# A change to a kernel

A Trainium2 kernel in raw Bass. Each change is traced through the code before it is run; then its result is given, and at the end why.

## The inputs

From the reference program:

~~~python
kernel_name = 'mk_xattn_ffn_d1_seqx_r2_6e580a'
~~~

The reference program's inputs, by name, type and shape:

~~~text
x: float32 [4, 2048, 512]
ctx_1024: float32 [4, 154, 512]
L0_xattn_Wq: float32 [512, 512]
L0_xattn_bq: float32 [512]
L0_xattn_Wk: float32 [512, 512]
L0_xattn_bk: float32 [512]
L0_xattn_Wv: float32 [512, 512]
L0_xattn_bv: float32 [512]
L0_xattn_Wo: float32 [512, 512]
L0_xattn_bo: float32 [512]
L0_ffn_w1: float32 [2048, 512]
L0_ffn_conv_w: float32 [2048, 1, 3]
L0_ffn_conv_b: float32 [2048]
L0_ffn_w2: float32 [512, 2048]
~~~

## The kernel

This version passes the check below. Parts that the changes do not touch are left out, as marked.

~~~python
from contextlib import ExitStack
import concourse.bass as bass
from concourse import mybir
ALU = mybir.AluOpType
ACT = mybir.ActivationFunctionType
AX = mybir.AxisListType
F32 = mybir.dt.float32
F16 = mybir.dt.float16
F8 = mybir.dt.float8e4
P = 128
HALF = 1536.0
ROUND = 1.5 * 2.0 ** 23
WS = 256.0
MASKED = -60000.0
EPS = 1e-5
QMAX = 127.0
def build(nc, x, ctx_in, Wq, bq, Wk, bk, Wv, bv, Wo, bo, w1, conv_w, conv_b, w2, out):
    NBATCH, L, D = x.shape
# ... lines 19 to 21 left out
    NG = D // P
# ... lines 23 to 25 left out
    CT = CH // P
    TB = 512
    TT = TB // P
    BPB = L // TB
    NB = NBATCH * BPB
# ... lines 31 to 34 left out
    PAIR = 2 * S
# ... lines 36 to 44 left out
    def at(t, per, k):
        return t * per + k
    with ExitStack() as ctx:
        def sb(name, shape, dt):
            return ctx.enter_context(nc.sbuf_tensor(name, shape, dt))
# ... lines 50 to 59 left out
        mhalf = sb("mhalf", [P, TT], F32)
# ... lines 61 to 74 left out
        xr = sb("xr", [P, 4, TT, D], F32)
# ... lines 76 to 80 left out
        osb = sb("osb", [P, NG, TB], F32)
# ... lines 82 to 96 left out
        nw1 = sb("nw1", [P, 4, TT], F32)
        nb1 = sb("nb1", [P, TT], F32)
        st2 = sb("st2", [P, TT, 6], F32)
        mv2 = sb("mv2", [P, TT, 2], F32)
# ... lines 101 to 106 stand in the diff
        negmT = sb("negmT", [H, TB], F16)
        ps = ctx.enter_context(nc.psum_tensor("ps", [P, 8, 512], F32))
        A = [ps[:, i, :] for i in range(6)]
# ... lines 110 to 115 stand in the diff
            return ps[:, 2 + 2 * (g % 2):4 + 2 * (g % 2), 0:2 * J * HV].rearrange("p u (e x) -> p u e x", x=HV)
        NF = NBATCH * (BPB - 1)
        N3 = 3 * NF
        xnf = xn[:].rearrange("p i d -> p (i d)")
        fxr = osb[0:N3, 0, :]
        fx2 = osb[0:NF, 1, :]
        fxq = osb[0:N3, 2, :].bitcast(F16)[:, 0:D]
        fxT = osb[:, 3, :].bitcast(F16)[:, 0:KT * N3].rearrange("p (k t) -> p k t", k=KT)
# ... lines 124 to 133 left out
        def halves(bank, n):
            return bank.bitcast(F16)[:, 0:n]
        def xq_half(k):
            return A[4 + k // 2].bitcast(F16)[:, (k % 2) * TB:(k % 2 + 1) * TB]
        def hc(c):
            return h[:, c // 2, :, c % 2]
        def hq(c):
            return hqb[:, c, :]
        def hlq(i):
            return osb[:, i, :].bitcast(F16)[:, 0:2 * D:2]
# ... lines 144 to 211 left out
        op_ok = sem("op_ok")
        x2_ok = sem("x2_ok")
        ln2 = sem("ln2")
        pw2 = sem("pw2")
        xq_ok = sem("xq_ok")
# ... lines 217 to 221 left out
        fx_out = [sem("fx_out_even"), sem("fx_out_odd")]
# ... lines 223 to 239 left out
        r2c = sem("r2c")
        u_ok = sem("u_ok")
        v_ok = sem("v_ok")
        hq_ok = sem("hq_ok")
        y_ok = sem("y_ok")
        out_ok = sem("out_ok")
# ... lines 246 to 250 left out
        class Share:
            def __init__(self, pool, pool_last):
                self.tiles = {True: pool, False: pool_last}
            def pool(self, s):
                return self.tiles[not isinstance(s, int) or s < NB]
            def dve(self, s):
                return tuple(c for c in range(CT) if c not in self.pool(s))
            def done(self, s, c):
                of_slot = self.pool if c in self.pool(s) else self.dve
                here = of_slot(s).index(c) + 1
                if isinstance(s, int) and s >= NB:
                    return (NB - 1) * len(of_slot(0)) + here
# ... lines 263 to 269 stand in the diff
        def slots(eng, slot):
            for s in range(-1, BPB - 1):
                slot(s, s % BPB, s // BPB)
            with eng.Fori(0, NBATCH - 1) as b:
                for j in range(BPB):
                    slot(b * BPB + (BPB - 1 + j), (BPB - 1 + j) % BPB, None, b)
            for s in range(NB - 1, NB + 2):
                slot(s, s % BPB, s // BPB)
        def s_is(s, n):
            return isinstance(s, int) and s == n
        def stages(s):
            if isinstance(s, int):
                return s + 1 < NB, 0 <= s < NB, 1 <= s <= NB, 2 <= s
            return True, True, True, True
        @block.sync
        def _(sp):
# ... lines 286 to 290 left out
            for i, b in enumerate((bq, bo, bk, bv)):
                sp.dma_start(osb[0:1, i, :], b.rearrange("(a d) -> a d", a=1)).then_inc(brow_in, 16)
# ... lines 293 to 336 left out
            def slot(s, m, b_static, b=None):
                do_q, do_a, do_f, do_m = stages(s)
# ... lines 339 to 370 left out
                if do_a:
                    sp.wait_ge(x2_ok, at(s, TT, TT))
                    sp.dma_start(fx_d[bass.ds(3 * s, 2), :], xr[P - 2:P, m, TT - 1, :]).then_inc(fx_out[m % 2], 16)
                    sp.dma_start(fx_d[3 * NB:3 * NB + 1, :] if s_is(s, 0) else fx_d[bass.ds(3 * s - 1, 1), :],
                                 xr[0:1, m, 0, :]).then_inc(fx_out[m % 2], 16)
                if s_is(s, NB):
                    for q in fx_out:
                        sp.wait_ge(q, 16 * NB)
                    sp.wait_ge(xqt_ok, KT * NB)
# ... lines 380 to 383 left out
                if s_is(s, NB + 1):
                    sp.wait_ge(stored, 16 * (NB - 1))
# ... lines 386 to 389 left out
                    for i in range(TT):
                        sp.wait_ge(out_ok, at(s, 4, i + 1 - 8))
                        sp.dma_start(of[(s - 2) * TB + i * P:(s - 2) * TB + (i + 1) * P, :],
                                     xr[:, (m + 2) % 4, i, :]).then_inc(stored, 16)
                elif do_m:
                    sp.wait_ge(out_ok, at(s, 4, 4 - 8))
                    sp.dma_start(of[bass.ds((s - 2) * TB, TB), :].rearrange("(i p) d -> p i d", p=P),
                                 xr[:, (m + 2) % 4]).then_inc(stored, 16)
# ... lines 398 to 406 left out
            sp.wait_ge(stored, 16 * (NB - 1) + 16 * NBATCH + 16 * TT)
        @block.gpsimd
        def _(pool):
            gp = nc.gpsimd
            gp.memset(identf[:], 0.0).then_inc(const_ok, 1)
            gp.memset(identh[:], 0.0).then_inc(const_ok, 1)
            gp.memset(onesf[:], 1.0).then_inc(const_ok, 1)
            gp.memset(va[:], 1.0).then_inc(const_ok, 1)
            gp.memset(maskq[:], 0.0).then_inc(const_ok, 1)
            gp.memset(maskk[:], 0.0).then_inc(const_ok, 1)
            gp.memset(maskt[:], 0.0).then_inc(const_ok, 1)
            gp.memset(negh[:], -HALF).then_inc(const_ok, 1)
            gp.memset(onesh[:], 1.0).then_inc(const_ok, 1)
            gp.memset(mhalf[:], -0.5).then_inc(const_ok, 1)
            gp.memset(kB[:], 0.0).then_inc(const_ok, 1)
            gp.memset(vt[:], 0.0).then_inc(const_ok, 1)
            gp.memset(kst[:], 0.0).then_inc(const_ok, 1)
            gp.memset(gall[:], 0.0).then_inc(const_ok, 1)
# ... lines 425 to 444 left out
            for j in range(J):
                gp.memset(vt[j * HD:j * HD + S1, :, j * HV + HD:(j + 1) * HV], 1.0).then_inc(const_ok, 1)
                one_by_one()
            gp.memset(kst[3 * HD:3 * HD + 1, :, 0:S], 1.0).then_inc(const_ok, 1)
            one_by_one()
            def slot(s, m, b_static, b=None):
                do_q, do_a, do_f, do_m = stages(s)
                for c in range(CT):
                    if do_q and c == 5:
                        pool.wait_ge(ln1, at(s, 7, 10))
                        gp.tensor_tensor(nw1[:, 1, :], nw1[:, 0, :], mhalf[:], ALU.pow).then_inc(pw1, 1)
                    if s_is(s, NB) and c == 1:
                        pool.wait_ge(fx_dve, 3)
                        gp.tensor_tensor(fnw[:, 1:2], fnw[:, 0:1], mhalf[0:N3, 0:1], ALU.pow).then_inc(fx_pw, 1)
                    if do_f and c in TAP.pool(s):
                        pool.wait_ge(c1_ok, at(s, CT, c + 1 - CT))
                        right = g[:, c % 4, 2:TB + 2]
                        gp.tensor_tensor(right, right, cw[:, c, 2:3].to_broadcast([P, TB]), ALU.mult).then_inc(c2m_ok, 1)
                        pool.wait_ge(c2m_ok, TAP.done(s, c))
                        gp.tensor_tensor(hc(c), hc(c), right, ALU.add).then_inc(c2p_ok, 1)
# ... lines 465 to 478 stand in the diff
            mm, tp = nc.tensor.matmul, nc.tensor.transpose
            pe.wait_ge(const_ok, CONSTS)
            def split_products(bank, terms, **kw):
                n = len(terms)
                for i, (a, b_) in enumerate(terms):
                    r = mm(bank, a, b_, start=i == 0, stop=i == n - 1, **kw)
# ... lines 485 to 508 left out
            def w_sums(w):
                pe.wait_ge(w_step, 9 * w + 2)
                mm(F[w][:, 0:1], onesf[:], mw[:, w, 0:1], start=True, stop=True).then_inc(w_sum, 1)
            def w_turn(w, c):
# ... lines 513 to 516 left out
                bank = halves(F[c % 2], 512)
# ... lines 518 to 536 left out
            for k in range(NG):
                for half in range(2):
# ... lines 539 to 544 left out
                    split_products(A[2 + n % 2][:, 0:PAIR], terms).then_inc(su_kv, 1)
# ... lines 546 to 564 left out
            def slot(s, m, b_static, b=None):
                do_q, do_a, do_f, do_m = stages(s)
# ... lines 567 to 570 left out
                def score(i):
                    gi, j = divmod(i, J + 1)
                    bank = A[i % 2]
# ... lines 574 to 612 left out
                def carry(bank):
                    mm(bank[:, 0:2], negh[:], onesh[:, 0:2], start=True, stop=True)
                def mm1(c):
                    if c == 0:
                        pe.wait_ge(src, at(s, 1, 0))
                        if s_is(s, 1):
# ... lines 619 to 628 stand in the diff
                    r.then_inc(h1_ok, 1)
                def fix_turn():
                    pe.wait_ge(fx_act, 1)
                    for k in range(KT):
                        r = tp(halves(A[0], KT * N3)[:, k * N3:(k + 1) * N3], fxq[:, k * P:(k + 1) * P], identh[0:N3, 0:N3])
                    r.then_inc(fx_pe, 1)
                    mm(A[1][:, 0:N3], fq[:, 0:1].to_broadcast([N3, P]), identf[0:N3, 0:N3], start=True, stop=True).then_inc(fx_pe, 1)
                def fix_mm1():
                    pe.wait_ge(fx_act, 2)
                    for c in range(CT):
                        for k in range(KT):
                            r = mm(A[2 + c // 8][:, (c % 8) * N3:(c % 8 + 1) * N3], w1T[:, k, c * P:(c + 1) * P], fxT[:, k, :],
                                   start=k == 0, stop=k == KT - 1)
                    r.then_inc(fx_pe, 1)
                def fix_turn_pm():
                    pe.wait_ge(fx_dve, 19)
                    tp(A[0][0:NF, 0:P], fpm, identf[:]).then_inc(fx_pe, 1)
                def fix_scales():
                    pe.wait_ge(fx_dve, 24)
                    mm(A[1][:, 0:NF], fm2[:, 3:4].to_broadcast([NF, P]), identf[0:NF, 0:NF], start=True, stop=True).then_inc(fx_pe, 1)
# ... lines 649 to 654 left out
                def turn_x(ks):
                    for k in ks:
# ... lines 657 to 662 left out
                        for i in range(TT):
                            r = tp(A[k][:, i * P:(i + 1) * P], xn[:, i, k * P:(k + 1) * P], identf[:])
                        r.then_inc(xt_ok, 1)
                def project_q(k):
# ... lines 667 to 672 left out
                    split_products(A[k], terms).then_inc(q_ok, 1)
                def turn_o():
                    pe.wait_ge(at_ok, at(s, NG, NG))
                    for k in range(NG):
                        if k == 2 and do_f:
                            pe.wait_ge(g_ok, at(s, 2 * CT + 1, -1))
                        for t in range(TT):
                            r = tp(OT[k][:, t * P:(t + 1) * P], osb[:, k, t * P:(t + 1) * P], identf[:])
                        r.then_inc(ot_ok, 1)
# ... lines 682 to 690 stand in the diff
                        mm(bank, onesh[0:2, 0:P], brow[:, 1, :], start=False, stop=True).then_inc(op_ok, 1)
                def query_scores(i, k):
                    mq = (m + 1) % BPB
                    n = i * NG + k
# ... lines 695 to 702 left out
                    for half in range(2):
                        bank = A[2 * (n % 2) + half][:, 0:PAIR]
                        r = mm(bank, qhl[:, 0, k, i * P:(i + 1) * P], kB[:, k, half * PAIR:(half + 1) * PAIR],
                               start=True, stop=not masked)
                        if masked:
                            r = mm(bank, identh[:], maskq[:, i].unsqueeze(1).to_broadcast([P, 2, S]), start=False, stop=True)
                    r.then_inc(sq_ok, 1)
                def turn_maxima():
                    pe.wait_ge(mx_ok, at(s, 16, 32))
                    bank = halves(A[0], TB)
                    for i in range(TT):
                        r = tp(bank[0:H, i * P:(i + 1) * P], negm[:, i, :], identh[:])
                    r.then_inc(mt_ok, 1)
                def turn_xq():
# ... lines 717 to 722 stand in the diff
                        r.then_inc(xqt_ok, 1)
                def spread_row():
                    if do_q:
                        pe.wait_ge(mx_ok, at(s, 16, 32))
                    pe.wait_ge(dgs_ok, at(s, 1, 1))
                    for i in range(TT):
                        r = mm(A[1][:, i * P:(i + 1) * P], qm1[:, 0, i:i + 1].to_broadcast([P, P]), identf[:], start=True, stop=True)
# ... lines 730 to 735 stand in the diff
                def spread_scales():
                    pe.wait_ge(fm, at(s, 5, 0))
                    for i in range(TT):
                        r = mm(F[0][:, i * P:(i + 1) * P], qm2[:, 3, i:i + 1].to_broadcast([P, P]), identf[:], start=True, stop=True)
                    r.then_inc(r2_ok, 1)
                def mm2(i):
# ... lines 742 to 752 stand in the diff
                            pe.wait_ge(out_ok, at(s, 4, i - 1 - 8))
                        elif s_is(s, NB + 1):
                            pe.wait_ge(out_ok, at(s, 4, i + 3 - 12))
                    mm(bank, negh[0:1, :], csum2[:], start=True, stop=False)
                    for c in range(CT):
                        r = mm(bank, hq(c)[:, i * P:(i + 1) * P], w2T[:, c, :], start=False, stop=c == CT - 1)
                    r.then_inc(y_ok, 1)
                for c in range(CT):
                    if do_f and c != LASTU + 2:
# ... lines 762 to 774 left out
                    if s_is(s, NB) and c in (3, 5, 7, 9):
                        mm2((c - 3) // 2)
                    if s_is(s, NB) and c == 6:
                        fix_turn()
                    if s_is(s, NB) and c == 8:
                        fix_mm1()
                    if s_is(s, NB) and c == LASTU + 1:
                        fix_turn_pm()
                    if s_is(s, NB) and c == CT - 1:
# ... lines 784 to 792 left out
                    if do_a and k == 1:
                        turn_o()
                if s_is(s, -1):
                    for k in range(CT):
# ... lines 797 to 825 stand in the diff
                if s_is(s, 0):
# ... lines 827 to 834 stand in the diff
                    spread_row()
            slot(-1, BPB - 1, -1)
            slot(0, 0, 0)
            slot(1, 1, 0)
# ... lines 839 to 842 left out
            for s in range(NB - 1, NB + 2):
                slot(s, s % BPB, s // BPB)
        @block.scalar
        def _(act):
            def copy(o, i, **kw):
                return nc.scalar.activation(o, i, ACT.Copy, **kw)
            n = 0
            for k in range(KT):
                for half in range(2):
                    act.wait_ge(su_tp, n + 1)
                    copy(ctxT[:, 0, k, half * PAIR:(half + 1) * PAIR], TURN[n % 4][:, 0:PAIR]).then_inc(su_hi, 1)
                    n += 1
            for WT in (WkT, WvT, WqT, WoT):
                for k in range(KT):
                    act.wait_ge(su_tp, n + 1)
                    copy(WT[:, 0, k, :], TURN[n % 4][:, :], scale=WS).then_inc(su_hi, 1)
                    n += 1
            n = 0
            for k in range(NG):
                for half in range(2):
# ... lines 863 to 866 left out
                    copy(khl[:, o:o + PAIR], A[2 + n % 2][:, 0:PAIR], scale=HD ** -0.5 / WS).then_inc(su_kvh, 1)
# ... lines 868 to 879 left out
            def slot(s, m, b_static, b=None):
                do_q, do_a, do_f, do_m = stages(s)
                def exp(i):
# ... lines 883 to 885 left out
                    nc.scalar.activation(pexp[:, i % 3, :], A[i % 2], ACT.Exp).then_inc(e_ok, 1)
                def tap0(c):
# ... lines 888 to 891 left out
                    nc.scalar.activation(hc(c), g[:, c % 4, 0:TB], ACT.Identity, bias=cb[:, c:c + 1],
                                         scale=cw[:, c, 0:1]).then_inc(c0_ok, 1)
                def silu(c):
                    act.wait_ge(c2p_ok if c in TAP.pool(s) else c2_ok, TAP.done(s, c))
                    nc.scalar.activation(hc(c), hc(c), ACT.Silu).then_inc(si_ok, 1)
                def r2_copy():
                    act.wait_ge(r2_ok, at(s, 1, 0))
                    copy(r2[:], F[0]).then_inc(r2c, 1)
                def rounded(c):
                    if c == 0 and do_m:
# ... lines 902 to 907 stand in the diff
                    if first:
                        pass
                    elif do_a:
                        act.wait_ge(xt_ok, at(s, KT, KT))
                        if not s_is(s, 0):
                            act.wait_ge(op_ok, at(s, TT, 0))
# ... lines 914 to 916 left out
                    for i in range(first, first + 2):
                        nc.scalar.activation(xn[:, i, :], xr[:, (m + 1) % 4, i, :], ACT.Identity, bias=nb1[:, i:i + 1],
                                             scale=nw1[:, 2, i:i + 1]).then_inc(xn_ok, 1)
                def x_high(k):
# ... lines 921 to 923 left out
                    copy(hl[:, 0, k, :], A[k]).then_inc(xth, 1)
                def q_high(k):
# ... lines 926 to 928 left out
                    copy(qhl[:, 0, k, :], A[k], scale=1.0 / WS).then_inc(qh_ok, 1)
                def at_high(k):
                    act.wait_ge(ot_ok, at(s, NG, k + 1))
                    copy(ah(k), OT[k]).then_inc(ah_ok, 1)
                for c in range(CT + 1):
                    if s_is(s, NB) and c == 5:
                        act.wait_ge(fx_dve, 12)
                        nc.scalar.activation(fxq, fxr, ACT.Copy, bias=HALF, scale=fq[:, 3:4]).then_inc(fx_act, 1)
                    if s_is(s, NB) and c == 6:
                        act.wait_ge(fx_pe, 2)
                        copy(fxT.rearrange("p k t -> p (k t)"), halves(A[0], KT * N3)).then_inc(fx_act, 1)
                        copy(fsr, A[1][:, 0:N3]).then_inc(fx_act, 1)
                    if s_is(s, NB) and c == 11:
                        act.wait_ge(fx_dve, 18)
                        nc.scalar.activation(fh, fh, ACT.Silu).then_inc(fx_act, 1)
# ... lines 944 to 949 stand in the diff
                        normalise1(2 * (c - 10))
                    if do_q and c == LASTU + 1:
                        for k in range(KT):
                            x_high(k)
                    if do_f and do_a and c > LASTU:
                        for k in SILUS[c - LASTU - 1]:
                            silu(k)
                    if do_f and not do_a and c >= 4:
                        silu(c - 4)
                if do_f:
# ... lines 960 to 964 left out
                if do_f:
                    for k in range(CT - 3, CT):
                        silu(k)
                if s_is(s, NB):
                    act.wait_ge(fx_dve, 25)
                    copy(fhq, fh, bias=HALF).then_inc(fx_act, 1)
                if do_q:
                    for k in range(NG):
# ... lines 973 to 984 stand in the diff
                if do_q:
                    act.wait_ge(mt_ok, at(s, 1, 2))
                    if do_a:
                        act.wait_ge(m_in, at(s, 16, 16))
                    copy(negmT[:], halves(A[0], TB)[0:H, :]).then_inc(mtc, 1)
# ... lines 990 to 998 stand in the diff
            ve = nc.vector
            dve.wait_ge(const_ok, CONSTS)
            dve.wait_ge(brow_in, 64)
            bl = hqb[0:1, 0:4, :]
            ve.tensor_scalar(osb[0:1, :, :], osb[0:1, :, :], WS, None, ALU.mult).then_inc(bias_ok, 1)
            dve.wait_ge(bias_ok, 1)
            for a, row in ((0, brow), (2, kvrow)):
                r = ve.tensor_copy(row[0:1, :, :], osb[0:1, a:a + 2, :])
            r.then_inc(bias_ok, 1)
            dve.wait_ge(bias_ok, 2)
            for a, row in ((0, brow), (2, kvrow)):
                r = ve.tensor_tensor(bl[:, a:a + 2], osb[0:1, a:a + 2, :], row[0:1, :, :], ALU.subtract)
            r.then_inc(bias_ok, 1)
            n = 0
            for k in range(KT):
                for half in range(2):
                    dve.wait_ge(su_hi, n + 1)
                    o = slice(half * PAIR, (half + 1) * PAIR)
                    ve.tensor_tensor(ctxT[:, 1, k, o], TURN[n % 4][:, 0:PAIR], ctxT[:, 0, k, o], ALU.subtract).then_inc(su_lo, 1)
                    n += 1
            for WT in (WkT, WvT, WqT, WoT):
                for k in range(KT):
                    dve.wait_ge(su_hi, n + 1)
                    ve.scalar_tensor_tensor(out=WT[:, 1, k, :], in0=TURN[n % 4][:, :], scalar=WS, in1=WT[:, 0, k, :],
                                            op0=ALU.mult, op1=ALU.subtract).then_inc(su_lo, 1)
                    n += 1
            n = 0
            for k in range(NG):
                for half in range(2):
                    dve.wait_ge(su_kvh, n + 1)
                    o = (k % 2) * 2 * SK + half * PAIR
                    ve.scalar_tensor_tensor(out=khl[:, o + SK:o + SK + PAIR], in0=A[2 + n % 2][:, 0:PAIR],
                                            scalar=HD ** -0.5 / WS, in1=khl[:, o:o + PAIR],
                                            op0=ALU.mult, op1=ALU.subtract).then_inc(su_kvl, 1)
                    n += 1
            def w_mean(w):
                dve.wait_ge(w_nat, 64 * (w + 1))
                ve.tensor_reduce(wsum[:], stage.rearrange("p (c k) -> p c k", k=D), AX.X, ALU.add,
                                 apply_absolute_value=True).then_inc(w_step, 1)
                dve.wait_ge(w_step, 9 * w + 1)
                ve.tensor_reduce(mw[:, w, 0:1], wsum[:], AX.X, ALU.add).then_inc(w_step, 1)
            def w_quant(w):
# ... lines 1041 to 1044 left out
                ve.tensor_scalar(mw[:, w, 1:2], F[w][:, 0:1], 1.0 / (CH * D), EPS, ALU.mult, ALU.max).then_inc(w_step, 1)
                dve.wait_ge(w_step, k0 + 3)
                ve.reciprocal(mw[:, w, 2:3], mw[:, w, 1:2]).then_inc(w_step, 1)
                ve.tensor_scalar(mw[:, w, 3:4], mw[:, w, 1:2], 1.0 / QMAX, None, ALU.mult).then_inc(w_step, 1)
                dve.wait_ge(w_step, k0 + 5)
                ve.tensor_scalar(nat, nat, mw[:, w, 2:3], 1.0, ALU.mult, ALU.min).then_inc(w_step, 1)
                dve.wait_ge(w_step, k0 + 6)
                ve.tensor_scalar(nat, nat, -1.0, ROUND, ALU.max, ALU.add).then_inc(w_step, 1)
                dve.wait_ge(w_step, k0 + 7)
                ve.tensor_scalar(tern, nat, ROUND, None, ALU.subtract).then_inc(w_step, 1)
# ... lines 1055 to 1063 left out
            def w_bias(w):
                dve.wait_ge(w_cs, w + 1)
                if w == 0:
                    ve.tensor_copy(bias1[:], F[0][:, 0:CT]).then_inc(w_step, 1)
                else:
                    ve.tensor_copy(csum2[:], F[0][0:1, :]).then_inc(w_step, 1)
            def rsqrt(sem_, s_off, per, base, nw):
                ve.tensor_tensor(nw[:, 2, :], nw[:, 1, :], nw[:, 1, :], ALU.mult).then_inc(sem_, 1)
                dve.wait_ge(sem_, at(s_off, per, base + 1))
                ve.scalar_tensor_tensor(out=nw[:, 3, :], in0=nw[:, 2, :], scalar=-0.5, in1=nw[:, 0, :],
                                        op0=ALU.mult, op1=ALU.mult).then_inc(sem_, 1)
                dve.wait_ge(sem_, at(s_off, per, base + 2))
                ve.scalar_tensor_tensor(out=nw[:, 2, :], in0=nw[:, 3, :], scalar=1.5, in1=nw[:, 1, :],
                                        op0=ALU.add, op1=ALU.mult).then_inc(sem_, 1)
                dve.wait_ge(sem_, at(s_off, per, base + 3))
            def slot(s, m, b_static, b=None):
                do_q, do_a, do_f, do_m = stages(s)
# ... lines 1081 to 1086 left out
                def norm1_stats():
# ... lines 1088 to 1093 left out
                    ve.tensor_scalar(nw1[:, 0, :], mv1[:, :, 1], EPS, None, ALU.add).then_inc(ln1, 1)
                def norm1():
# ... lines 1096 to 1099 left out
                    ve.scalar_tensor_tensor(out=nb1[:], in0=mv1[:, :, 0], scalar=-1.0, in1=nw1[:, 2, :],
                                            op0=ALU.mult, op1=ALU.mult).then_inc(ln1, 1)
# ... lines 1102 to 1123 left out
                def dequant(c):
                    if c >= 4:
                        dve.wait_ge(c2p_ok if c - 4 in TAP.pool(s) else c2_ok, TAP.done(s, c - 4))
                    neighbours(c)
                    dve.wait_ge(h1_ok, at(s, CT, c + 1 - CT))
                    ve.scalar_tensor_tensor(out=g[:, c % 4, 1:TB + 1], in0=F[(c + 1) % 2], scalar=bias1[:, c:c + 1],
                                            in1=srow[:], op0=ALU.add, op1=ALU.mult).then_inc(g_ok, 1)
                def fix_stats():
                    dve.wait_ge(fx_in, 16 * 2 * NBATCH)
                    ve.bn_stats(fst, fxr).then_inc(fx_dve, 1)
# ... lines 1134 to 1136 left out
                    ve.tensor_scalar(fnw[:, 0:1], fmv[:, 1:2], EPS, None, ALU.add).then_inc(fx_dve, 1)
                def fix_quantise():
                    dve.wait_ge(fx_pw, 1)
                    ve.tensor_tensor(fnw[:, 2:3], fnw[:, 1:2], fnw[:, 1:2], ALU.mult).then_inc(fx_dve, 1)
                    dve.wait_ge(fx_dve, 4)
                    ve.scalar_tensor_tensor(out=fnw[:, 3:4], in0=fnw[:, 2:3], scalar=-0.5, in1=fnw[:, 0:1],
                                            op0=ALU.mult, op1=ALU.mult).then_inc(fx_dve, 1)
                    dve.wait_ge(fx_dve, 5)
                    ve.scalar_tensor_tensor(out=fnw[:, 2:3], in0=fnw[:, 3:4], scalar=1.5, in1=fnw[:, 1:2],
                                            op0=ALU.add, op1=ALU.mult).then_inc(fx_dve, 1)
                    dve.wait_ge(fx_dve, 6)
                    ve.tensor_scalar(fxr, fxr, fmv[:, 0:1], fnw[:, 2:3], ALU.subtract, ALU.mult).then_inc(fx_dve, 1)
                    dve.wait_ge(fx_dve, 7)
                    ve.tensor_reduce(fq[:, 0:1], fxr, AX.X, ALU.max, apply_absolute_value=True).then_inc(fx_dve, 1)
# ... lines 1151 to 1154 left out
                    ve.tensor_scalar(fq[:, 0:1], fq[:, 1:2], mw[0:N3, 0, 3:4], None, ALU.mult).then_inc(fx_dve, 1)
                    dve.wait_ge(fx_dve, 10)
                    ve.tensor_scalar(fq[:, 3:4], fq[:, 2:3], QMAX, None, ALU.mult).then_inc(fx_dve, 1)
                def fix_conv():
                    dve.wait_ge(fx_pe, 3)
                    dve.wait_ge(fx_act, 3)
                    for half in range(2):
                        o = slice(8 * half, 8 * half + 8)
                        ve.tensor_tensor(fg[:, o, :], A[2 + half][:, 0:8 * N3].rearrange("p (c t) -> p c t", c=8),
                                         bias1[:, o].unsqueeze(2).to_broadcast([P, 8, N3]), ALU.add).then_inc(fx_dve, 1)
                    dve.wait_ge(fx_dve, 14)
                    ve.tensor_tensor(fg, fg, fsr.unsqueeze(1).to_broadcast([P, CT, N3]), ALU.mult).then_inc(fx_dve, 1)
                    dve.wait_ge(fx_dve, 15)
                    fg4 = fg.rearrange("p c (t r) -> p c t r", r=3)
                    ve.tensor_tensor(fg4, fg4, cw[:].unsqueeze(2).to_broadcast([P, CT, NF, 3]), ALU.mult).then_inc(fx_dve, 1)
                    dve.wait_ge(fx_dve, 16)
                    ve.tensor_reduce(fh, fg4, AX.X, ALU.add).then_inc(fx_dve, 1)
                    dve.wait_ge(fx_dve, 17)
                    ve.tensor_tensor(fh, fh, cb[:].unsqueeze(2).to_broadcast([P, CT, NF]), ALU.add).then_inc(fx_dve, 1)
                def fix_absmax():
                    dve.wait_ge(fx_act, 4)
                    ve.tensor_reduce(fpm, fh.rearrange("p c t -> p t c"), AX.X, ALU.max, apply_absolute_value=True).then_inc(fx_dve, 1)
                def fix_scales():
                    dve.wait_ge(fx_pe, 4)
                    ve.tensor_reduce(fm2[:, 0:1], A[0][0:NF, 0:P], AX.X, ALU.max).then_inc(fx_dve, 1)
# ... lines 1180 to 1183 left out
                    ve.tensor_scalar(fm2[:, 4:5], fm2[:, 1:2], mw[0:NF, 1, 3:4], None, ALU.mult).then_inc(fx_dve, 1)
                    dve.wait_ge(fx_dve, 23)
                    ve.tensor_scalar(fm2[:, 3:4], fm2[:, 2:3], QMAX, None, ALU.mult).then_inc(fx_dve, 1)
                def fix_scaled():
                    dve.wait_ge(fx_pe, 5)
                    ve.tensor_tensor(fh, fh, A[1][:, 0:NF].unsqueeze(1).to_broadcast([P, CT, NF]), ALU.mult).then_inc(fx_dve, 1)
                def fix_result():
                    dve.wait_ge(fx_pe, 6)
                    ve.scalar_tensor_tensor(out=fx2, in0=A[2][0:NF, :], scalar=fm2[:, 4:5], in1=fx2,
                                            op0=ALU.mult, op1=ALU.add).then_inc(fx_dve, 1)
                def taps(c):
                    dve.wait_ge(c0_ok, at(s, CT, c + 1 - CT))
                    ve.scalar_tensor_tensor(out=hc(c), in0=g[:, c % 4, 1:TB + 1], scalar=cw[:, c, 1:2],
                                            in1=hc(c), op0=ALU.mult, op1=ALU.add).then_inc(c1_ok, 1)
                    if c in TAP.dve(s):
                        dve.wait_ge(c1_ok, at(s, CT, c + 1 - CT))
                        ve.scalar_tensor_tensor(out=hc(c), in0=g[:, c % 4, 2:TB + 2], scalar=cw[:, c, 2:3],
                                                in1=hc(c), op0=ALU.mult, op1=ALU.add).then_inc(c2_ok, 1)
                def absmax(k):
                    dve.wait_ge(si_ok, at(s, CT, 8 * (k + 1) - CT))
                    ve.tensor_reduce((pm, r2)[k][:], h[:, 4 * k:4 * k + 4].rearrange("p a t e -> p t a e"), AX.XY, ALU.max,
                                     apply_absolute_value=True).then_inc(pm_ok, 1)
# ... lines 1206 to 1208 left out
                def scales2():
                    dve.wait_ge(pmt_ok, at(s, 1, 0))
                    ve.tensor_reduce(qm2[:, 0, :], F[0].rearrange("p (i n) -> p i n", n=P),
                                     AX.X, ALU.max).then_inc(fm, 1)
# ... lines 1213 to 1216 left out
                    ve.tensor_scalar(s2[:, (m + 1) % 2, :], qm2[:, 1, :], mw[:, 1, 3:4], None, ALU.mult).then_inc(fm, 1)
# ... lines 1218 to 1220 left out
                    ve.tensor_scalar(qm2[:, 3, :], qm2[:, 2, :], QMAX, None, ALU.mult).then_inc(fm, 1)
                def x_low(k):
                    dve.wait_ge(xth, at(s, KT, KT + k + 1))
                    ve.tensor_tensor(hl[:, 1, k, :], A[k], hl[:, 0, k, :], ALU.subtract).then_inc(xtl, 1)
                def q_low(k):
                    dve.wait_ge(qh_ok, at(s, NG, NG + k + 1))
                    ve.scalar_tensor_tensor(out=qhl[:, 1, k, :], in0=A[k], scalar=1.0 / WS, in1=qhl[:, 0, k, :],
                                            op0=ALU.mult, op1=ALU.subtract).then_inc(ql_ok, 1)
                def attention(k):
# ... lines 1230 to 1234 left out
                    elif k == 0:
                        dve.wait_ge(xqt_ok, at(s, KT, 0))
                    dve.wait_ge(rz_ok, at(s, NG, k + 1))
                    ve.tensor_tensor(osb[:, k, :].rearrange("p (u e d) -> p u e d", u=2, d=HD), opair(k)[:, :, :, 0:HD],
                                     rz[:, k].unsqueeze(3).to_broadcast([P, 2, 2 * J, HD]), ALU.mult).then_inc(at_ok, 1)
                def at_low(k):
                    dve.wait_ge(ah_ok, at(s, NG, k + 1))
# ... lines 1242 to 1251 stand in the diff
                    n = i * NG + k
                    dve.wait_ge(sq_ok, at(s, 16, 16 + n + 1))
                    if n == 0 and do_a:
                        dve.wait_ge(mt_ok, at(s, 1, 1))
                    banks = ps[:, 2 * (n % 2):2 * (n % 2) + 2, 0:PAIR].rearrange("p b (e s) -> p b e s", s=S)
                    ve.tensor_reduce(negm[:, i, k * J:(k + 1) * J].rearrange("p (b e) -> p b e", b=2), banks,
                                     AX.X, ALU.max, negate=True).then_inc(mx_ok, 1)
                def scaled(c):
# ... lines 1260 to 1296 stand in the diff
                    if s_is(s, -1) and c == 9:
                        w_mean(0)
                    if s_is(s, -1) and c == 15:
                        w_quant(0)
# ... lines 1301 to 1307 left out
                    if s_is(s, NB) and c in (4, 6, 8, 10):
                        result((c - 4) // 2)
                    if s_is(s, NB) and c == 1:
                        fix_stats()
                    if s_is(s, NB) and c == 3:
                        fix_quantise()
                    if s_is(s, NB) and c == 9:
                        fix_conv()
                    if s_is(s, NB) and c == 12:
# ... lines 1317 to 1337 left out
                if s_is(s, NB):
                    fix_scaled()
                if do_f:
                    absmax(0)
                if do_a:
                    for k in range(NG):
                        at_low(k)
# ... lines 1345 to 1379 stand in the diff
                    fix_result()
                if s_is(s, NB + 1):
                    for i in range(TT):
                        result(i)
# ... lines 1384 to 1390 left out
            for s in range(NB - 1, NB + 2):
# ... lines 1392 to 1408 left out
~~~

## The check

Each version is built for the chip and then run in the instruction-level simulator with its race detector on. The run must end, and the outputs must be finite and agree with the reference within bounds. A version can fail by a data race, a semaphore race, a deadlock, NaN or inf, wrong values, a read of memory that it has not written, or a refusal by the build. The simulator fills memory that was never written with NaN and refuses most reads of bytes that still belong to an earlier tile.

## Change 1, to the kernel above

~~~diff
--- before.py
+++ after.py
@@ -101,6 +101,8 @@
         nw2 = sb("nw2", [P, 4, TT], F32)
         qm1 = sb("qm1", [P, 4, TT], F32)
         qm2 = sb("qm2", [P, 4, TT], F32)
+        qx = sb("qx", [P, 3, TT], F32)
+        qb = sb("qb", [P, 2, TT], F32)
         tick = sb("tick", [P, 1], F32)
         s2 = sb("s2", [P, 2, TT], F32)
         negm = sb("negm", [P, TT, H], F16)
@@ -110,6 +112,8 @@
         F = [ps[:, 6 + i, :] for i in range(2)]
         TURN = [A[0], A[1], A[4], A[5]]
         OT = [A[5], A[4], F[0], F[1]]
+        OB = [A[4], A[5], F[0], F[1]]
+        YB = [A[4], A[5], F[1], A[4]]
         def obank(g, half):
             return A[2 + 2 * (g % 2) + half]
         def opair(g):
@@ -263,7 +267,7 @@
                 return at(s, len(of_slot(s)), here - len(of_slot(s)))
         TAP = Share((0, 1, 2, 3, 4, 5, 6, 8, 9, 10, 11, 12, 13, 14, 15), (0, 1, 2, 4, 5, 6, 8, 9, 10, 12, 14))
         SCALE = Share(tuple(range(CT)), (2, 5, 8, 11, 14))
-        EARLY = CT // 2
+        EARLY = 4
         def score_tiles(c):
             n = LASTU + 1
             return range(NS * c // n, NS * (c + 1) // n) if c < n else range(0)
@@ -465,14 +469,13 @@
                 def scaled(tiles):
                     for c in tiles:
                         gp.tensor_tensor(hc(c), hc(c), r2[:], ALU.mult).then_inc(u_ok, 1)
+                if do_a:
+                    pool.wait_ge(ln2, at(s, 14, 3))
+                    gp.tensor_tensor(nw2[:, 1, :], nw2[:, 0, :], mhalf[:], ALU.pow).then_inc(pw2, 1)
+                    pool.wait_ge(ln2, at(s, 14, 14))
                 if do_f:
                     pool.wait_ge(r2c, at(s, 1, 0))
-                    scaled(SCALE.pool(s)[:EARLY])
-                if do_a:
-                    pool.wait_ge(ln2, at(s, 11, 3))
-                    gp.tensor_tensor(nw2[:, 1, :], nw2[:, 0, :], mhalf[:], ALU.pow).then_inc(pw2, 1)
-                if do_f:
-                    scaled(SCALE.pool(s)[EARLY:])
+                    scaled(SCALE.pool(s))
             slots(pool, slot)
         @block.tensor
         def _(pe):
@@ -619,10 +622,10 @@
                             pe.wait_ge(w_step, 18)
                     if c >= 2:
                         pe.wait_ge(g_ok, at(s, 2 * CT + 1, 2 * (c - 1) - 2 * CT - 1))
+                    elif c == 1 and not s_is(s, 1):
+                        pe.wait_ge(r2c, at(s, 1, -1))
                     elif ffn_before:
-                        pe.wait_ge(out_ok, at(s, 4, 3 + c - 12))
-                    elif s_is(s, 2) and c == 1:
-                        pe.wait_ge(r2c, 1)
+                        pe.wait_ge(out_ok, at(s, 4, 3 - 12))
                     carry(F[(c + 1) % 2])
                     for k in range(KT):
                         r = mm(F[(c + 1) % 2], w1T[:, k, c * P:(c + 1) * P], xqT[:, k, :], start=k == 0, stop=k == KT - 1)
@@ -682,9 +685,7 @@
                 def project_out(i, k):
                     if i == 0 and k != 1:
                         pe.wait_ge(al_ok, at(s, NG, max(k + 1, 2)))
-                    if i >= 2 and k == 0:
-                        pe.wait_ge(x2_ok, at(s, TT, i - 1))
-                    bank = A[4 + i % 2]
+                    bank = OB[i]
                     for a, part in ((0, ah), (0, al), (1, ah)):
                         mm(bank, part(k)[:, i * P:(i + 1) * P], WoT[:, a, k, :], start=k == 0 and a == 0 and part is ah, stop=False)
                     if k == KT - 1:
@@ -717,6 +718,8 @@
                     for k in range(KT):
                         if k == 0:
                             pe.wait_ge(xq_ok, at(s, TT, TT))
+                            if do_m:
+                                pe.wait_ge(out_ok, at(s, 4, 4 - 8))
                         bank = xq_half(k)
                         for i in range(TT):
                             r = tp(bank[:, i * P:(i + 1) * P], hlq(i)[:, k * P:(k + 1) * P], identh[:])
@@ -730,6 +733,8 @@
                     r.then_inc(sr_ok, 1)
                 def turn_pm():
                     pe.wait_ge(pm_ok, at(s, 3, 0))
+                    if do_a:
+                        pe.wait_ge(x2_ok, at(s, TT, 3))
                     for i in range(TT):
                         r = tp(F[0][:, i * P:(i + 1) * P], pm[:, i * P:(i + 1) * P], identf[:])
                     r.then_inc(pmt_ok, 1)
@@ -742,11 +747,11 @@
                     if i == 0:
                         pe.wait_ge(hq_ok, at(s, CT, -CT))
                     if do_a:
-                        bank = F[1] if i < 3 else F[0]
-                        if i == 3:
-                            pe.wait_ge(r2c, at(s, 1, 0))
-                        elif i:
-                            pe.wait_ge(out_ok, at(s, 4, i - 8))
+                        bank = YB[i]
+                        if i < 3:
+                            pe.wait_ge(x2_ok, at(s, TT, (1, 2, 4)[i]))
+                        else:
+                            pe.wait_ge(out_ok, at(s, 4, 1 - 8))
                     else:
                         bank = A[4 + i % 2]
                         if i >= 2:
@@ -797,29 +802,29 @@
                         w_turn(0, k)
                     w_colsums(0)
                 if do_a:
-                    for i in range(2):
+                    for i in range(TT):
                         for k in range(KT):
                             project_out(i, k)
+                if do_f:
+                    turn_pm()
                 if do_a and do_m:
                     mm2(0)
                 if do_f:
-                    turn_pm()
+                    spread_scales()
                 if do_a and do_m:
                     mm2(1)
-                if do_f:
-                    spread_scales()
-                if do_a and do_m:
-                    mm2(2)
+                if s_is(s, 0):
+                    pe.wait_ge(x2_ok, TT)
                 for i in range(TT):
+                    if do_a and i == 3:
+                        turn_xq()
                     for k in range(NG):
                         if do_q:
                             query_scores(i, k)
-                        if do_a and i < 2:
-                            project_out(i + 2, k)
                         if s_is(s, 0):
                             w_turn(1, i * NG + k)
-                    if do_a and do_m and i == 0:
-                        mm2(3)
+                    if do_a and do_m and i < 2:
+                        mm2(2 + i)
                 if s_is(s, NB + 1):
                     for i in range(TT):
                         mm2(i)
@@ -827,8 +832,6 @@
                     w_colsums(1)
                 if s_is(s, NB):
                     fix_mm2()
-                if do_a:
-                    turn_xq()
                 if do_q:
                     turn_maxima()
                 if do_a:
@@ -902,6 +905,9 @@
                         act.wait_ge(y_ok, at(s, TT, -TT))
                     act.wait_ge(u_ok if c in SCALE.pool(s) else v_ok, SCALE.done(s, c))
                     copy(hq(c), hc(c), bias=HALF).then_inc(hq_ok, 1)
+                def rounded_late(c):
+                    act.wait_ge(u_ok, SCALE.done(s - 1, c))
+                    copy(hq(c), hc(c), bias=HALF).then_inc(hq_ok, 1)
                 def normalise1(first):
                     if first == 0:
                         act.wait_ge(ln1, at(s, 7, 14))
@@ -944,6 +950,9 @@
                     if do_a:
                         for i in score_tiles(c):
                             exp(i)
+                    if do_m and not s_is(s, NB + 1):
+                        for k in range(EARLY + 2 * c, min(EARLY + 2 * c + 2, CT)):
+                            rounded_late(k)
                     if do_f and c >= 1:
                         tap0(c - 1)
                     if do_q and c in (10, 11):
@@ -973,12 +982,15 @@
                         q_high(k)
                 if do_f:
                     r2_copy()
+                if do_a:
+                    act.wait_ge(ln2, at(s, 14, 14))
+                    for i in range(TT):
+                        nc.scalar.activation(hlq(i), xr[:, m, i, :], ACT.Identity, bias=qb[:, 1, i:i + 1],
+                                             scale=qm1[:, 3, i:i + 1]).then_inc(xq_ok, 1)
+                if do_f:
                     for c in range(EARLY if do_a else CT):
                         rounded(c)
                 if do_a:
-                    act.wait_ge(ln2, at(s, 11, 11))
-                    for i in range(TT):
-                        nc.scalar.activation(hlq(i), osb[:, i, :], ACT.Copy, bias=HALF, scale=qm1[:, 3, i:i + 1]).then_inc(xq_ok, 1)
                     for k in range(KT):
                         act.wait_ge(xqt_ok, at(s, KT, k + 2 - k % 2))
                         copy(xqT[:, k, :], xq_half(k)).then_inc(xqc, 1)
@@ -990,9 +1002,6 @@
                 if do_a:
                     act.wait_ge(sr_ok, at(s, 1, 1))
                     copy(srow[:], A[1]).then_inc(src, 1)
-                if do_f and do_a:
-                    for c in range(EARLY, CT):
-                        rounded(c)
             slots(act, slot)
         @block.vector
         def _(dve):
@@ -1242,10 +1251,12 @@
                     ve.tensor_tensor(al(k), OT[k], ah(k), ALU.subtract).then_inc(al_ok, 1)
                 def residual(i):
                     dve.wait_ge(op_ok, at(s, TT, i + 1))
-                    ve.scalar_tensor_tensor(out=xr[:, m, i, :], in0=A[4 + i % 2], scalar=1.0 / WS, in1=xr[:, m, i, :],
+                    ve.scalar_tensor_tensor(out=xr[:, m, i, :], in0=OB[i], scalar=1.0 / WS, in1=xr[:, m, i, :],
                                             op0=ALU.mult, op1=ALU.add).then_inc(x2_ok, 1)
                     dve.wait_ge(x2_ok, at(s, TT, i + 1))
-                    r = ve.bn_stats(st2[:, i, :], xr[:, m, i, :])
+                    ve.bn_stats(st2[:, i, :], xr[:, m, i, :])
+                    ve.tensor_reduce(qx[:, 0, i:i + 1], xr[:, m, i, :], AX.X, ALU.max)
+                    r = ve.tensor_reduce(qx[:, 1, i:i + 1], xr[:, m, i, :], AX.X, ALU.min)
                     if i == TT - 1:
                         r.then_inc(ln2, 1)
                 def maximum(i, k):
@@ -1260,37 +1271,41 @@
                     dve.wait_ge(r2c, at(s, 1, 0))
                     ve.tensor_tensor(hc(c), hc(c), r2[:], ALU.mult).then_inc(v_ok, 1)
                 def norm2():
-                    dve.wait_ge(ln2, at(s, 11, 1))
+                    dve.wait_ge(ln2, at(s, 14, 1))
                     ve.memset(tick[:], 0.0)
                     for i in range(TT):
                         r = ve.bn_aggr(mv2[:, i, :], st2[:, i, :])
                     r.then_inc(ln2, 1)
-                    dve.wait_ge(ln2, at(s, 11, 2))
+                    dve.wait_ge(ln2, at(s, 14, 2))
                     ve.tensor_scalar(nw2[:, 0, :], mv2[:, :, 1], EPS, None, ALU.add).then_inc(ln2, 1)
+                    ve.tensor_tensor(qx[:, 0, :], qx[:, 0, :], mv2[:, :, 0], ALU.subtract)
+                    ve.tensor_tensor(qx[:, 1, :], mv2[:, :, 0], qx[:, 1, :], ALU.subtract).then_inc(ln2, 1)
+                    dve.wait_ge(ln2, at(s, 14, 4))
+                    ve.tensor_tensor(qx[:, 2, :], qx[:, 0, :], qx[:, 1, :], ALU.max).then_inc(ln2, 1)
                 def quantise():
                     dve.wait_ge(pw2, at(s, 1, 1))
-                    rsqrt(ln2, s, 11, 3, nw2)
-                    dve.wait_ge(op_ok, at(s, TT, TT))
-                    for i in range(TT):
-                        r = ve.tensor_scalar(osb[:, i, :], xr[:, m, i, :], mv2[:, i, 0:1], nw2[:, 2, i:i + 1],
-                                             ALU.subtract, ALU.mult)
-                    r.then_inc(ln2, 1)
-                    dve.wait_ge(ln2, at(s, 11, 7))
+                    rsqrt(ln2, s, 14, 5, nw2)
                     if not (isinstance(s, int) and s == 0):
                         dve.wait_ge(sr_ok, at(s, 1, 0))
-                    ve.tensor_reduce(qm1[:, 0, :], osb[:], AX.X, ALU.max, apply_absolute_value=True).then_inc(ln2, 1)
-                    dve.wait_ge(ln2, at(s, 11, 8))
+                    ve.tensor_tensor(qm1[:, 0, :], qx[:, 2, :], nw2[:, 2, :], ALU.mult).then_inc(ln2, 1)
+                    dve.wait_ge(ln2, at(s, 14, 9))
                     ve.tensor_scalar(qm1[:, 1, :], qm1[:, 0, :], EPS, None, ALU.max).then_inc(ln2, 1)
-                    dve.wait_ge(ln2, at(s, 11, 9))
+                    dve.wait_ge(ln2, at(s, 14, 10))
                     ve.reciprocal(qm1[:, 2, :], qm1[:, 1, :]).then_inc(ln2, 1)
                     ve.tensor_scalar(qm1[:, 0, :], qm1[:, 1, :], mw[:, 0, 3:4], None, ALU.mult).then_inc(dgs_ok, 1)
-                    dve.wait_ge(ln2, at(s, 11, 10))
-                    ve.tensor_scalar(qm1[:, 3, :], qm1[:, 2, :], QMAX, None, ALU.mult).then_inc(ln2, 1)
+                    dve.wait_ge(ln2, at(s, 14, 11))
+                    ve.scalar_tensor_tensor(out=qm1[:, 3, :], in0=qm1[:, 2, :], scalar=QMAX, in1=nw2[:, 2, :],
+                                            op0=ALU.mult, op1=ALU.mult).then_inc(ln2, 1)
+                    dve.wait_ge(ln2, at(s, 14, 12))
+                    ve.scalar_tensor_tensor(out=qb[:, 0, :], in0=mv2[:, :, 0], scalar=-1.0, in1=qm1[:, 3, :],
+                                            op0=ALU.mult, op1=ALU.mult).then_inc(ln2, 1)
+                    dve.wait_ge(ln2, at(s, 14, 13))
+                    ve.tensor_scalar(qb[:, 1, :], qb[:, 0, :], HALF, None, ALU.add).then_inc(ln2, 1)
                 def result(i):
                     if i == 0:
                         dve.wait_ge(fx_out[m % 2], at(s, 16, -16 * (m % 2)))
                     dve.wait_ge(y_ok, at(s, TT, i + 1 - 2 * TT))
-                    bank = (F[0] if i == 3 else F[1]) if do_a else A[4 + i % 2]
+                    bank = YB[i] if do_a else A[4 + i % 2]
                     ve.scalar_tensor_tensor(out=xr[:, (m + 2) % 4, i, :], in0=bank, scalar=s2[:, m % 2, i:i + 1],
                                             in1=xr[:, (m + 2) % 4, i, :], op0=ALU.mult, op1=ALU.add).then_inc(out_ok, 1)
                 for c in range(CT + 2):
@@ -1345,35 +1360,35 @@
                 if do_f:
                     absmax(1)
                     merge()
-                if do_a and do_m:
-                    result(0)
                 if do_q:
                     for k in range(NG):
                         q_low(k)
+                if do_a:
+                    residual(0)
+                    residual(1)
+                    residual(2)
                 if do_f:
                     scales2()
                 if do_a:
-                    residual(0)
-                    residual(1)
+                    residual(3)
+                    norm2()
+                if do_a and do_m:
+                    result(0)
+                if do_a:
+                    quantise()
                 if do_a and do_m:
                     result(1)
                 if do_f:
                     for c in SCALE.dve(s):
                         scaled(c)
                 for i in range(TT):
-                    if do_a and i == 3:
-                        quantise()
                     for k in range(NG):
                         if do_q:
                             maximum(i, k)
                         if s_is(s, 0):
                             w_copy(1, i * NG + k)
-                    if do_a and i < 2:
-                        residual(i + 2)
-                        if do_m:
-                            result(i + 2)
-                        if i == 1:
-                            norm2()
+                    if do_a and do_m and i < 2:
+                        result(i + 2)
                 if s_is(s, 0):
                     w_bias(1)
                 if s_is(s, NB):
~~~

### Trace

1. Hunks in order.
   - SBUF gains qx [P,3,TT] and qb [P,2,TT].
   - Bank maps are added: OB = A4, A5, F0, F1 and YB = A4, A5, F1, A4.
   - EARLY becomes 4.
   - Pool does the pow first, waits ln2 14, then scales all 16.
   - mm1(1) waits r2c instead of out_ok.
   - project_out uses OB and loses its x2_ok wait.
   - turn_xq gains an out_ok wait and moves to i == 3.
   - turn_pm gains an x2_ok wait, and mm2 uses YB.
   - ACT gains rounded_late, and hlq is now made from xr with bias qb.
   - DVE takes max and min per tile, ln2 grows from 11 to 14, and residual, norm2, quantise and result are reordered.

2. ln2 count per slot.
   - The last min reduce gives 1, bn_aggr 2, the EPS add 3, the second subtract 4 and the max 5.
   - rsqrt with base 5 gives 6, 7, 8 and waits 8. Then qm1[0] is 9, qm1[1] 10, reciprocal 11, qm1[3] 12, qb[0] 13, qb[1] 14.
   - The waits 9, 10, 11, 12, 13 match their producers, and Pool's 3 covers nw2[0]. The total equals the stride.

3. Are qx bytes read early? The reduces for i = 0..2 carry no increment, but the last min does, and `dve.wait_ge(ln2, at(s, 14, 1))` precedes norm2. The VectorE queue is strict FIFO by the Trainium skill (PSUM page), and bn_stats and bn_aggr are already covered by a last increment in this way. The two subtracts touch different rows, and the wait on 4 stands before the max. Every row of qx and qb has a writer before its reader.

4. Arithmetic. max(max-mean, mean-min) times rstd is the absolute maximum of the normalised row. Scale is QMAX·rstd/amax and bias is 1536 - mean·scale, so the fp16 output rounds to an integer as before. The fp32 bias near 1536 has an error around 1e-4 of one level, which flips only rare near-ties. A [P,1] bias and scale are legal for the activation.

5. Does hlq overwrite osb while turn_o still reads it? The removed `dve.wait_ge(op_ok, at(s, TT, TT))` protected this. ACT now waits ln2 14, which follows residual(3) with its op_ok 4s+4, and those matmuls follow the transposes on PE. The order is kept.

6. Can the next slot overwrite qb, qm1[3] or xr while ACT reads them? quantise waits `sr_ok, at(s, 1, 0)`. That spread_row follows turn_xq on PE, which waited `xq_ok, at(s, TT, TT)`, so ACT had finished. xr[m] is next written by result in slot s+2, later still. For slot NB-1's tile, the result in NB+1 waits y_ok, whose mm2 needs slot NB's hq_ok.

7. OB banks.
   - project_out(0,0) waits al_ok 2, freeing OT[0] = A5 and OT[1] = A4. Steps k = 2 and 3 wait for 3 and 4, freeing F0 and F1 before i = 2.
   - turn_pm writes F0 after x2_ok 4s+3, that is after residual(2).
   - DVE runs residual 0, 1, 2, then scales2, then residual(3). All project_out precede turn_pm, so no cycle arises.

8. YB banks.
   - mm2(0) on A4 waits x2_ok +1, mm2(1) on A5 waits +2, and mm2(2) on F1 waits +4.
   - mm2(3) on A4 waits out_ok 4s-7, which is result(0) of this slot.
   - DVE issues result 0 and 1 before the maxima, 2 after maximum(0,·) and 3 after maximum(1,·). PE issues mm2(2) and mm2(3) after the same score rows.
   - turn_xq at i = 3 waits out_ok 4s-4, all four results, before writing A4 and A5. In slots 0 and 1 the xq_ok wait implies the residual reads are finished.

9. mm1 in the next slot.
   - c = 0 uses F1 and waits out_ok 4s-9, three results of slot s-1, so YB[2] is read.
   - At s = 2 its src wait follows dgs_ok, hence residual(3).
   - c = 1 uses F0 and waits r2c = s-1. F0's last reader is r2_copy, because YB no longer contains F0.
   - The definition of ffn_before is left out. The old branch for s = 2 shows it is false there, and s = 1 has the w_step 18 wait.

10. Slot 0 turns w1 and w2 through F0 and F1, which OB now uses. `pe.wait_ge(x2_ok, TT)` precedes w_turn(1, ·), so both have been read.

11. rounded_late.
    - Slot 1 rounds 0..3. Slot 2 rounds 4..15 at c = 0..5, giving hq_ok 16 = 16(s-1), exactly mm2(0)'s wait. `SCALE.done(s - 1, c)` at s = 2 gives c+1, matching Pool's sixteen u_ok of slot 1. At s = NB it gives slot NB-1's full pool share.
    - Is hc(c) overwritten first? tap0(c-1) comes after indices up to 5+2c are rounded, and for a late tile its g_ok wait leads back, through dequant's wait on the taps of four tiles earlier, to a tap0 that ACT issued after that tile's rounding.
    - Is hqb still read? rounded(0) of the previous slot waited for all its y_ok, and the late ones follow on ACT.
    - r2 is rewritten by absmax(1) after si_ok 16. Those silus follow the late waits on u_ok, so Pool has finished with r2.

12. Deadlock in slot NB, the tightest point.
    - PE reaches mm2(0) at c = 3 and needs hq_ok from ACT's c = 5.
    - ACT before that needs tap0(3), silu(0) and fx_dve 12. fix_quantise is at DVE c = 3, before result(0) at c = 4. taps(0) is needed for silu(0).
    - tap0(3) needs dequant(3) and so mm1(3). The mm1 call is left out, but it belongs to the block printed ahead of the mm2 line. ACT rounds 14 and 15 ahead of tap0(4), so mm1(4) is not needed. No cycle shows.

13. Deadlock in a middle slot. Pool's ln2 14 needs pw2, which it has already given, and sr_ok of the slot before. r2c needs spread_scales, behind mm2(0), whose hq_ok comes from ACT's early iterations. ACT reaches hlq after r2_copy and rounded(0) after that. mm2(3) does not depend on rounded(0). turn_xq needs only hlq and result(3). All of these advance.

14. attention in the next slot waits xqt_ok before rewriting osb. xqT is rewritten after turn_xq, behind all mm1 of the slot. srow is rewritten after sr_ok, behind dgs_ok and so behind every dequant.

15. Weighing. No printed line yields a fault. The riskiest new access is the late rounding into hqb and its wait in slot NB, closed by ACT placing `rounded_late(k)` ahead of `tap0(c - 1)`. The next is the reuse of F0, closed by turn_pm's `x2_ok` wait. The remaining risk lies in unseen lines. The forecast is a pass.

Verdict before the run: it passes the check (chance of passing: 83 in 100).

### Result

The version failed with a semaphore race.

~~~text
SemaphoreRace: DVE (I-13028) waits for semaphore $163 fx_out_odd >= 224, which can be met by SP (I-472) (incremented it to 208), SP (I-479) (incremented it to 224) and also by SP (I-553) (incremented it to 240), SP (I-554) (incremented it to 256): on hardware the wait may pass after either.
~~~

## Trying a fix

The message is complete. DVE's threshold 224 is `at(s, 16, -16 * (m % 2))` in `result(0)` of slot 15, whose m is odd. Each odd slot adds 32, so slots 1 to 13 give 7·32 = 224: I-472 and I-479 belong to slot 13, I-553 and I-554 to slot 15. SP issues slot 15's two after `x2_ok, at(s, TT, TT)`, which `residual(3)` supplies. The change moved `result(0)` behind `residual(3)`, so they are ordered neither after the wait nor after slot 13's completions. So for the race detector their increments could meet the wait in place of slot 13's. One repair is to put the wait ahead of the last `x2_ok`. Before `residual(0)` serves both parities and keeps the new order of results; slots without `do_a` issue no such DMA and keep the old place.

~~~diff
--- before.py
+++ after.py
@@ -1303,5 +1303,5 @@
                     ve.tensor_scalar(qb[:, 1, :], qb[:, 0, :], HALF, None, ALU.add).then_inc(ln2, 1)
                 def result(i):
-                    if i == 0:
+                    if i == 0 and not do_a:
                         dve.wait_ge(fx_out[m % 2], at(s, 16, -16 * (m % 2)))
                     dve.wait_ge(y_ok, at(s, TT, i + 1 - 2 * TT))
@@ -1365,4 +1365,6 @@
                         q_low(k)
                 if do_a:
+                    if do_m:
+                        dve.wait_ge(fx_out[m % 2], at(s, 16, -16 * (m % 2)))
                     residual(0)
                     residual(1)
~~~

With the wait ahead of `residual(0)`, this slot's two `fx_out` DMAs need an `x2_ok` that DVE gives only afterwards, so their increments are ordered after the wait. The counted DMAs belong to slot s-2 and need nothing from slot s, so no cycle arises, and no count changes. The `xr` overwrite still follows the wait. What remains is a second fault hidden by the first, perhaps in the reused banks or in lines left out. Chance of passing: 84 in 100.

The patched version passed the check.

The pass confirms that this order satisfies the race detector; the patched version was not run on a chip. The patch moves the wait for both semaphores of `fx_out`, though the message named only the odd one. It puts the four residuals behind the wait on slot s-2's row stores, as the kernel before change 1 did. A wait placed just ahead of `residual(3)` would also hold SP back and free the first three.

## Why change 1 failed

The deciding rule is in the Trainium skill (DMA: Bandwidth & Descriptors): completion is not FIFO, and a later DMA's early increments can fill the count on a shared semaphore. An increment that a wait did not count is safe when it is ordered after the wait or after the increments counted. Before the change `result(0)` stood ahead of `residual(0)`, which gave the first of these orders.

The trace in hindsight. Step 6 is true as far as it goes: "xr[m] is next written by result in slot s+2, later still" holds for ACT's reads. It asked about ACT alone and left out other readers of that tile, among them SP's stores from `xr[P - 2:P, m, TT - 1, :]` and `xr[0:1, m, 0, :]`. No step visited `fx_out`. Step 15 is false: "No printed line yields a fault" and "The remaining risk lies in unseen lines" are both wrong, since the stores, the wait and the new order are all printed.

Step 7 wrote down the new DVE order, residual 0, 1, 2, scales2, residual 3, and asked only about the banks and a cycle. Step 8 followed `result` through out_ok and passed over its first wait. No step asked which increments could meet that wait once it had moved. Step 10 is also partly false, without bearing on the failure: slot 0 turns only w2, by `w_turn(1, i * NG + k)`, while w1 is turned in slot -1 by `w_turn(0, k)`.

To carry over. When a wait on a DMA semaphore moves later on its engine, list the increments that engine now makes first and check whether one releases a further DMA on the same semaphore before the wait has passed. Such a DMA is harmless if something else orders it after the wait or after the increments that the wait counts.
